# A change to a kernel

A Trainium2 kernel in raw Bass. Each change is traced through the code before it is run; then its result is given, and at the end why.

## The inputs

The reference program's inputs, by name, type and shape:

~~~text
x: float32 [64, 128, 128]
ctx_1024: float32 [64, 120, 128]
L0_xattn_Wq: float32 [128, 128]
L0_xattn_bq: float32 [128]
L0_xattn_Wk: float32 [128, 128]
L0_xattn_bk: float32 [128]
L0_xattn_Wv: float32 [128, 128]
L0_xattn_bv: float32 [128]
L0_ffn_router_w: float32 [8, 128]
L0_ffn_actor_w1: float32 [50, 128]
L0_ffn_actor_b1: float32 [50]
L0_ffn_actor_w2: float32 [6, 50]
L0_ffn_actor_b2: float32 [6]
L0_ffn_gate_w: float32 [8, 336, 128]
L0_ffn_up_w: float32 [8, 336, 128]
L0_ffn_down_w: float32 [8, 128, 336]
~~~

## The kernel

This version passes the check below. Parts that the changes do not touch are left out, as marked.

~~~python
from contextlib import ExitStack
import numpy as np
import concourse.bass as bass
from concourse import mybir
F32 = mybir.dt.float32
F16 = mybir.dt.float16
U32 = mybir.dt.uint32
ALU = mybir.AluOpType
ACT = mybir.ActivationFunctionType
AX = mybir.AxisListType
P = 128
BATCHES, CTX = 64, 120
BB = 4
NT = BB * P
NC = BB * CTX
BLOCKS = BATCHES // BB
EXPERTS, HIDDEN = 8, 336
ROWS = P // EXPERTS
TILES = HIDDEN // ROWS
ALL = BLOCKS * TILES
ACTOR, KMAX = 50, 6
EPS = 1e-5
GELU_C, GELU_A = 0.7978845608028654, 0.044715
SCALE = float(P) ** -0.5
TINY = 2.0 ** -126
TANH_TOP = 30.0
LEAD, LAG = 2, 3
LOOP_FIRST, LOOP_END, LAST_TURN = 4, 12, BLOCKS
G_BANKS, U_BANKS, RING, HRING = 2, 3, 3, 7
WARM = 9
HALF, LOGITS = 64, KMAX + EXPERTS
W_TOP = (2.0 ** 8, 2.0 ** 15, 2.0 ** 15)
H_SCALE = 2.0 ** -7
S_SCALE = 256.0
PART = TILES // 3
WEIGHT_PARTS = ((0, 0), (1, 0), (2, 0), (0, 1), (1, 1), (2, 1), (0, 2), (1, 2), (2, 2))
PREPARED = 3
HIGH_AT = {0: 3, 1: 4, 4: 5, 6: 6, 7: 7, 10: 8}
LOW_AT = {1: 3, 2: 4, 5: 5, 7: 6, 8: 7, 12: 8}
def program(nc, x, ctx_t, consts, consts16, gate_t, up_t, down_t, out):
    x_blocks = x.rearrange("(t b p) d -> t p b d", b=BB, p=P)
    out_blocks = out.rearrange("(t b p) d -> t p b d", b=BB, p=P)
    ctx_blocks = ctx_t.rearrange("p (t n) -> t p n", n=NC)
    with ExitStack() as stack:
        def sb(name, shape, dt=F32):
            return stack.enter_context(nc.sbuf_tensor(name, shape, dt))
        def sem(name):
            return stack.enter_context(nc.semaphore(name))
        bank = [stack.enter_context(nc.psum_tensor(f"bank{k}", [P, 512], F32)) for k in range(8)]
        gate_bank, up_bank, y_bank, x0, x1 = bank[0:2], bank[2:5], bank[5], bank[6], bank[7]
        consts_sb = sb("consts_sb", [P, consts.shape[1]])
        start = 0
        def const(width, rows=P):
            nonlocal start
            start += width
            return consts_sb[0:rows, start - width:start]
# ... lines 57 to 144 left out
        w_hi_done, w_lo_done, warm_ready = sem("w_hi_done"), sem("w_lo_done"), sem("warm_ready")
# ... lines 146 to 148 left out
        t1_done, xnt_ready, kp_done, kt_ready, vp_done, v_ready = (
            sem(n) for n in ("t1_done", "xnt_ready", "kp_done", "kt_ready", "vp_done", "v_ready"))
# ... lines 151 to 153 left out
        ln2_stats, ln2_mv, ln2_ve, ln2_less, ln2_rstd, ln2_shift, xn2_ready, t2_done, xn2t_ready = (
            sem(n) for n in ("ln2_stats", "ln2_mv", "ln2_ve", "ln2_less", "ln2_rstd", "ln2_shift", "xn2_ready",
                             "t2_done", "xn2t_ready"))
# ... lines 157 to 173 left out
        def wait(eng, s, value):
            if not isinstance(value, int) or value > 0:
                eng.wait_ge(s, value)
        def is_block(n):
            return not isinstance(n, int) or 0 <= n < BLOCKS
        def is_tile(n):
            return not isinstance(n, int) or 0 <= n < ALL
        def upto(n):
            return min(n + 1, BLOCKS) if isinstance(n, int) else n + 1
        def weight_part(n):
            k, c = WEIGHT_PARTS[n]
            return k, slice(c * PART * P, (c + 1) * PART * P)
        def turns(eng, turn):
            for t in range(LOOP_FIRST):
                turn(t, t % 2)
            with eng.Fori(LOOP_FIRST // 2, LOOP_END // 2) as i:
                turn(2 * i, 0)
                turn(2 * i + 1, 1)
            for t in range(LOOP_END, LAST_TURN + 1):
                turn(t, t % 2)
        block = stack.enter_context(nc.Block())
        @block.sync
        def _(sp):
            def load_x(n, par):
                wait(sp, x2_ready, n - 1)
                sp.dma_start(x_in[par][:], x_blocks[n]).then_inc(x_loaded[par], 16)
            def load_ctx(n, par):
                wait(sp, vp_done, n - 1)
                sp.dma_start(ctx_in[par][:], ctx_blocks[n]).then_inc(ctx_loaded[par], 16)
            def load_weights(k, w):
                for c in range(3):
                    cols = slice(c * PART * P, (c + 1) * PART * P)
                    sp.dma_start(raw[k][:, cols], w[:, cols]).then_inc(weights_in[3 * k + c], 16)
            load_x(0, 0)
            load_ctx(0, 0)
            load_x(1, 1)
            load_ctx(1, 1)
            load_weights(0, gate_t)
            load_weights(1, up_t)
            load_weights(2, down_t)
            for n in range(2, 4):
                load_ctx(n, n % 2)
                load_x(n, n % 2)
            def turn(t, par):
                if is_block(t + 4):
                    load_ctx(t + 4, par)
                    load_x(t + 4, par)
                if is_block(t - 1):
                    sp.wait_ge(out_ready, t)
                    sp.dma_start(out_blocks[t - 1], out_sb[1 - par][:]).then_inc(stored[1 - par], 16)
            turns(sp, turn)
            for par in range(2):
                sp.wait_ge(stored[par], 16 * (BLOCKS // 2))
        @block.tensor
        def _(pe):
            mm, transpose = nc.tensor.matmul, nc.tensor.transpose
            def turn_x(n, dst=x0):
                pe.wait_ge(xn_ready, n + 1)
                if dst is x0:
                    wait(pe, x2_ready, n)
                    wait(pe, bc_ready, upto(n - 2))
                for b in range(BB):
                    last = transpose(dst[:, b * P:(b + 1) * P], xn_nat[:, b, :], ident_sb)
                last.then_inc(t1_done, 1)
            def key_weights():
                pe.wait_ge(wq_chain, 3)
                mm(gate_bank[0][:, 0:P], wk_sb, wq_even[:], start=True, stop=True)
                mm(gate_bank[0][:, P:P + 1], wq_even[:], bk_col, start=True, stop=True).then_inc(key_done, 1)
            def energies(n, dst=x0):
                pe.wait_ge(xnt_ready, n + 1)
                pe.wait_ge(kt_ready, n + 1)
                for b in range(BB):
                    last = mm(dst[:, b * CTX:(b + 1) * CTX], xn_t[:, b * P:(b + 1) * P],
                              k_t[:, b * CTX:(b + 1) * CTX], start=True, stop=True)
                last.then_inc(e_done, 1)
            def values(n, par, dst=x0):
                pe.wait_ge(ctx_loaded[par], 8 * (n - par) + 16)
                if dst is x0:
                    pe.wait_ge(below_ready, n + 1)
                for b in range(BB):
                    last = mm(dst[0:CTX, b * P:(b + 1) * P], ctx_in[par][:, b * CTX:(b + 1) * CTX], wv_t,
                              start=True, stop=True)
                last.then_inc(vp_done, 1)
            def attend(n, dst=x0):
                pe.wait_ge(ptt_ready, n + 1)
                pe.wait_ge(v_ready, n + 1)
                for b in range(BB):
                    last = mm(dst[:, b * P:(b + 1) * P], probs_t[:, b * P:(b + 1) * P], v_sb[:, b * P:(b + 1) * P],
                              start=True, stop=True)
                last.then_inc(o_done, 1)
            def score_transposes(n):
                pe.wait_ge(s16_ready, n + 1)
                wait(pe, x2_ready, upto(n + 1))
                for b in range(BB):
                    last = transpose(x0[0:2 * EXPERTS, :].bitcast(F16)[:, b * P:(b + 1) * P], score16[:, b, :],
                                     ident16_sb)
                last.then_inc(st_done, 1)
            def score_broadcast(n):
                pe.wait_ge(st_ready, n + 1)
                mm(x0[:], sel_sb, score_t[:], start=True, stop=True).then_inc(bc_done, 1)
            def turn_x2(n):
                pe.wait_ge(xn2_ready, n + 1)
                wait(pe, kt_ready, upto(n + 1))
                wait(pe, out_ready, n - 2)
                for b in range(BB):
                    last = transpose(x1[:, b * P:(b + 1) * P], xn2_nat[:, b, :], ident_sb)
                last.then_inc(t2_done, 1)
            def actor_router(n):
                pe.wait_ge(xn2t_ready, n + 1)
                for odd in range(2):
                    tokens = xn2_t[:].rearrange("p (h s n) -> p s h n", h=2, s=2)[:, odd]
                    last = mm(x1[odd * HALF:(odd + 1) * HALF, 0:2 * P].rearrange("p (h n) -> p h n", h=2), ar_t, tokens,
                              start=True, stop=True)
                last.then_inc(ah_done, 1)
            def probs_transposes(n, dst=x1):
                pe.wait_ge(exp_done, n + 1)
                if dst is x1:
                    wait(pe, al_ready, upto(n - 1))
                if isinstance(n, int) and n < 2:
                    pe.wait_ge(kt_ready, n + 1)
                for b in range(BB):
                    last = transpose(dst[0:CTX, b * P:(b + 1) * P], probs[:, b, :], ident_sb)
                last.then_inc(pt_done, 1)
            def logits(n):
                pe.wait_ge(gelu_ready, n + 1)
                for h in range(2):
                    last = mm(x1[:, 2 * h * LOGITS:2 * (h + 1) * LOGITS], a_gelu2[:, h * P:(h + 1) * P], logits_sb,
                              start=True, stop=True)
                last.then_inc(al_done, 1)
            def result_transposes(n):
# ... lines 304 to 308 left out
                last.then_inc(yt_done, 1)
            def keys(n, par, dst=x1):
                pe.wait_ge(ctx_loaded[par], 8 * (n - par) + 16)
                if dst is x1:
                    wait(pe, out_ready, n - 3)
                    wait(pe, ptt_ready, n)
                    wait(pe, al_ready, n - 1)
                if isinstance(n, int) and n == 0:
                    pe.wait_ge(key_ready, 2)
                mm(dst[:, 0:NC], key_t[:], ctx_in[par][:], start=True, stop=True).then_inc(kp_done, 1)
            def split_product(dst, w, tile, hi, lo, start, stop):
                cols = slice(tile * P, (tile + 1) * P)
                mm(dst, w_hi[w][:, cols], lo, start=start, stop=False)
                mm(dst, w_lo[w][:, cols], hi, start=False, stop=False)
                return mm(dst, w_hi[w][:, cols], hi, start=False, stop=stop)
            def weights_turned(i, lo, hi):
                pe.wait_ge(w_max_ready, i + 1)
                if i == 0:
                    pe.wait_ge(key_ready, 2)
                else:
                    pe.wait_ge(v_ready, 2)
                transpose((gate_bank[0], y_bank)[i][0:hi - lo, 0:P], w_max[:, lo:hi], ident_sb).then_inc(w_turned, 1)
            def weights_spread(i, lo, hi):
                pe.wait_ge(w_top_ready, 2 * i + 2)
                mm((gate_bank[0], y_bank)[i][:, P:P + hi - lo], w_top[0:hi - lo, i * P:(i + 1) * P],
                   consts_sb[0:hi - lo, 0:hi - lo], start=True, stop=True).then_inc(w_spread, 1)
            def gate(t, par, j):
                n = TILES * t + j
                if isinstance(t, int) and t == 0 and j == 0:
                    pe.wait_ge(w_mul_ready, 1)
                if j == 0:
                    pe.wait_ge(hi_ready, t + 1)
                    pe.wait_ge(lo_ready, t + 1)
                if isinstance(t, int) and t == 0 and j % PART == 0:
                    pe.wait_ge(w_lo_done, 3 * (j // PART) + 1)
                wait(pe, silu_ready, n - G_BANKS + 1)
                split_product(gate_bank[(par + j) % G_BANKS][:], 0, j, xn_hi[par][:], xn_lo[par][:], True, True)\
                    .then_inc(gate_done, 1)
            def up(t, par, j):
                n = TILES * t + j
                if isinstance(t, int) and t == 0 and j % PART == 0:
                    pe.wait_ge(w_lo_done, 3 * (j // PART) + 2)
                if isinstance(t, int) and t == 0 and j < U_BANKS:
                    pe.wait_ge(x2_ready, 2)
                    pe.wait_ge(ptt_ready, 2)
                    pe.wait_ge(v_ready, 2)
                wait(pe, hid_lo_ready, n - U_BANKS + 1)
                split_product(up_bank[j % U_BANKS][:], 1, j, xn_hi[par][:], xn_lo[par][:], True, True)\
                    .then_inc(up_done, 1)
            def down(t, par, j):
                n = TILES * t + j
                if isinstance(t, int) and t == 0 and j % PART == 0:
                    pe.wait_ge(w_lo_done, 3 * (j // PART) + 3)
                pe.wait_ge(hid_lo_ready, n + 1)
                if isinstance(t, int) and t == 0 and j == 0:
                    pe.wait_ge(y_scale_ready, 1)
                if j == 0:
                    wait(pe, y_ready, t)
                split_product(y_bank[:], 2, j, hid_hi[j % HRING][:], hid_lo[j % HRING][:], j == 0, j == TILES - 1)\
                    .then_inc(down_done, 1)
            def turn(t, par):
                nxt = 1 - par
                for j in range(TILES):
                    if j == 1 and is_block(t + 1):
                        turn_x2(t + 1)
                    if j == 3 and is_block(t + 1):
                        actor_router(t + 1)
                    if j == 4 and is_block(t + 2):
                        turn_x(t + 2)
                    if j == 7 and is_block(t + 2):
                        energies(t + 2)
                    if j == 8 and is_block(t + 1):
                        logits(t + 1)
                    if j == 10 and is_block(t + 2):
                        values(t + 2, par)
                    if j == 12 and is_block(t + 2):
                        probs_transposes(t + 2)
                    if j == 14 and is_block(t + 2):
                        attend(t + 2)
                    if j == 15 and is_block(t - 1):
                        result_transposes(t - 1)
                    if j == 17 and is_block(t + 1):
                        score_transposes(t + 1)
                    if j == 18 and is_block(t + 3):
                        keys(t + 3, nxt)
                    if j == 19 and is_block(t + 1):
                        score_broadcast(t + 1)
                    if is_tile(TILES * t + j + LEAD):
                        if j + LEAD < TILES:
                            gate(t, par, j + LEAD)
                        else:
                            gate(t + 1, nxt, j + LEAD - TILES)
                    if is_tile(TILES * t + j):
                        up(t, par, j)
                    if is_tile(TILES * t + j - LAG):
                        if j >= LAG:
                            down(t, par, j - LAG)
                        else:
                            down(t - 1, nxt, j - LAG + TILES)
            pe.wait_ge(warm_ready, 1)
            for _ in range(WARM):
                mm(gate_bank[1][:], xn_hi[1][:, 0:P], xn_hi[1][:], start=True, stop=True)
            pe.wait_ge(consts_in, 16)
            pe.wait_ge(consts16_in, 16)
            key_weights()
            keys(0, 0)
            values(0, 0, up_bank[2])
            keys(1, 1, up_bank[1])
            turn_x(0)
            energies(0)
            values(1, 1, y_bank)
            probs_transposes(0)
            turn_x(1, up_bank[0])
            attend(0)
            energies(1, up_bank[0])
            weights_turned(0, 0, 2)
            weights_spread(0, 0, 2)
            turn_x2(0)
            probs_transposes(1, up_bank[1])
            actor_router(0)
            attend(1, up_bank[0])
            logits(0)
            gate(0, 0, 0)
            gate(0, 0, 1)
            weights_turned(1, 2, 3)
            weights_spread(1, 2, 3)
            score_transposes(0)
            score_broadcast(0)
            keys(2, 0)
            turns(pe, turn)
        @block.scalar
        def _(act):
            af = nc.scalar.activation
            def weight_high(n):
                k, cols = weight_part(n)
                act.wait_ge(w_mul_ready, 1 if k < 2 else 2)
                af(w_hi[k][:, cols], raw[k][:, cols], ACT.Copy, scale=w_mul[:, k:k + 1]).then_inc(w_hi_done, 1)
            def weight_sums(n):
                k, c = divmod(n, 3)
                cols = slice(c * PART * P, (c + 1) * PART * P)
                act.wait_ge(weights_in[n], 16)
                af(w_hi[k][:, cols], raw[k][:, cols], ACT.Abs, accum_out=w_abs[:, k, c:c + 1])\
                    .then_inc(w_sum_ready, 1)
            def norm1(n, par, lo, hi):
                act.wait_ge(ln1_shift, n + 1)
                wait(act, t1_done, n)
                for b in range(lo, hi):
                    last = af(xn_nat[:, b, :], x_in[par][:, b, :], ACT.Identity, bias=shift1[:, b:b + 1],
                              scale=rstd1[:, b:b + 1])
                if hi == BB:
                    last.then_inc(xn_ready, 1)
            def norm2(n, lo, hi):
                act.wait_ge(ln2_shift, n + 1)
                wait(act, t2_done, n)
                for b in range(lo, hi):
                    last = af(xn2_nat[:, b, :], x2_all[:, n, b, :], ACT.Identity, bias=shift2[:, b:b + 1],
                              scale=rstd2[:, b:b + 1])
                if hi == BB:
                    last.then_inc(xn2_ready, 1)
            def turned_x(n, src=x0):
                act.wait_ge(t1_done, n + 1)
                wait(act, e_done, n)
                af(xn_t[:], src[:], ACT.Identity, bias=ones_col[:]).then_inc(xnt_ready, 1)
            def turned_x2(n):
                act.wait_ge(t2_done, n + 1)
                wait(act, ah_done, n)
                wait(act, lo_ready, n)
                af(xn2_t[:], x1[:], ACT.Copy).then_inc(xn2t_ready, 1)
            def x2_high(n, par):
                act.wait_ge(xn2t_ready, n + 1)
                wait(act, up_done, TILES * (n - 1))
                af(xn_hi[par][:], xn2_t[:], ACT.Copy).then_inc(hi_ready, 1)
            def keys(n, src=x1):
                act.wait_ge(kp_done, n + 1)
                wait(act, e_done, n)
                af(k_t[:], src[:, 0:NC], ACT.Identity, bias=key_col[:]).then_inc(kt_ready, 1)
            def actor(n):
                act.wait_ge(ah_done, n + 1)
                wait(act, gelu_ready, n)
                af(a_sb[:], x1[:, 0:2 * P], ACT.Identity, bias=b1_col).then_inc(a_ready, 1)
            def square(n):
                act.wait_ge(a_ready, n + 1)
                af(x1[:, 0:2 * P], x1[:, 0:2 * P], ACT.Square, bias=b1_root[:], scale=sq_scale[:]).then_inc(sq_ready, 1)
            def tanh(n):
                act.wait_ge(arg_ready, n + 1)
                af(x1[:, 0:2 * P], x1[:, 0:2 * P], ACT.Tanh, bias=tanh_bias[:], scale=tanh_scale[:])\
                    .then_inc(tanh_ready, 1)
            def exps(n):
                act.wait_ge(below_ready, n + 1)
                wait(act, pt_done, n)
                wait(act, sum_ready, n)
                af(probs[:].rearrange("p b n -> p (b n)"), below[:], ACT.Exp).then_inc(exp_done, 1)
            def router_exps(n):
                act.wait_ge(rless_ready, n + 1)
                wait(act, prob_ready, n)
                af(route_exp[:], route_less[:], ACT.Exp).then_inc(rexp_ready, 1)
            def turned_probs(n, src=x1):
                act.wait_ge(pt_done, n + 1)
                wait(act, o_done, n)
                af(probs_t[:], src[0:CTX, :], ACT.Copy).then_inc(ptt_ready, 1)
            def score_copy(n):
                act.wait_ge(st_done, n + 1)
                wait(act, bc_done, n)
                af(score_t[:], x0[0:2 * EXPERTS, :].bitcast(F16)[:, 0:NT], ACT.Copy).then_inc(st_ready, 1)
            def score_spread(n, par):
                act.wait_ge(bc_done, n + 1)
                wait(act, weighted_ready, TILES * (n - 1))
                af(score_bc[par][:], x0[:], ACT.Copy, scale=1.0 / S_SCALE).then_inc(bc_ready, 1)
            def result_copy(n):
                act.wait_ge(down_done, TILES * (n + 1))
                wait(act, yt_done, n)
                if isinstance(n, int) and n == 0:
                    act.wait_ge(y_scale_ready, 1)
                af(y_sb[:], y_bank[:], ACT.Copy, scale=y_scale[:, 1:2]).then_inc(y_ready, 1)
            def high(t, j):
                n = TILES * t + j
                act.wait_ge(hid_ready, n + 1)
                wait(act, down_done, n - HRING + 1)
                af(hid_hi[j % HRING][:], up_bank[j % U_BANKS][:], ACT.Copy).then_inc(hid_hi_ready, 1)
            def gated(t, par, j):
                n = TILES * t + j
                act.wait_ge(gate_done, n + 1)
                wait(act, weighted_ready, n - RING + 1)
                af(silu[j % RING][:], gate_bank[(par + j) % G_BANKS][:], ACT.Silu, scale=silu_scale[:])\
                    .then_inc(silu_ready, 1)
            def turn(t, par):
                nxt = 1 - par
                for j in range(TILES):
# ... lines 537 to 559 left out
                    if j == 9 and (is_block(t + 1) or is_block(t + 2)):
                        nc.scalar.preload_act_table(ACT.Exp)
                        if is_block(t + 1):
                            router_exps(t + 1)
                        if is_block(t + 2):
                            exps(t + 2)
                        nc.scalar.preload_act_table(ACT.Silu)
                    if j == 12 and is_block(t + 2):
                        turned_probs(t + 2)
                    if j == 13 and is_block(t + 3):
                        norm1(t + 3, nxt, 0, 2)
                    if j == 14 and is_block(t + 3):
                        norm1(t + 3, nxt, 2, BB)
                    if j == 17 and is_block(t + 1):
                        score_copy(t + 1)
                    if j == 18 and is_block(t + 3):
                        keys(t + 3)
                    if j == 19 and is_block(t + 1):
                        score_spread(t + 1, nxt)
                    if j == 19 and is_block(t + 2):
                        norm2(t + 2, 0, 2)
                    if j == 20 and is_block(t + 2):
                        norm2(t + 2, 2, BB)
                    if isinstance(t, int) and t == 0 and j in HIGH_AT:
                        weight_high(HIGH_AT[j])
            act.dma_start(consts_sb[:], consts).then_inc(consts_in, 16)
            act.dma_start(consts16_sb[:], consts16).then_inc(consts16_in, 16)
            act.wait_ge(consts_in, 16)
            nc.scalar.preload_act_table(ACT.Exp)
            act.wait_ge(key_done, 1)
            af(key_t[:], gate_bank[0][:, 0:P], ACT.Copy, scale=SCALE).then_inc(key_ready, 1)
            af(key_col[:], gate_bank[0][:, P:P + 1], ACT.Copy, scale=SCALE).then_inc(key_ready, 1)
            act.wait_ge(key_ready, 2)
            act.wait_ge(setup_dve, 4)
            act.wait_ge(setup_pool, 8)
            keys(0)
            turned_x(0)
            norm1(1, 1, 0, 2)
            keys(1, up_bank[1])
            exps(0)
            norm1(1, 1, 2, BB)
            turned_probs(0)
            turned_x(1, up_bank[0])
            for n in range(3, 6):
                weight_sums(n)
            exps(1)
            weight_sums(6)
            turned_x2(0)
            x2_high(0, 0)
            turned_probs(1, up_bank[1])
            actor(0)
            square(0)
            tanh(0)
            weight_sums(7)
            router_exps(0)
            nc.scalar.preload_act_table(ACT.Silu)
            weight_high(0)
            weight_high(1)
            weight_sums(8)
            gated(0, 0, 0)
            gated(0, 0, 1)
            score_copy(0)
            score_spread(0, 0)
            norm2(1, 0, BB)
            norm1(2, 0, 0, BB)
            keys(2)
            weight_high(2)
            turns(act, turn)
        @block.gpsimd
        def _(pool):
            g = nc.gpsimd
            g.memset(xn_hi[1][:], 0.0).then_inc(warm_ready, 1)
            g.memset(eps_sb[:], EPS).then_inc(setup_pool, 1)
            g.memset(neg_half[:], -0.5).then_inc(setup_pool, 1)
            g.memset(neg_one[:], -1.0).then_inc(setup_pool, 1)
            g.memset(s_scale[:], S_SCALE).then_inc(setup_pool, 1)
# ... lines 636 to 640 left out
            def over(col, n):
                return col.unsqueeze(2).broadcast_to([P, BB, n])
            def rstd_1(n):
                pool.wait_ge(ln1_mv, n + 1)
                wait(pool, xn_ready, n)
                g.tensor_tensor(ve1[:], mv1[:, :, 1], eps_sb[:], ALU.add).then_inc(ln1_ve, 1)
                g.tensor_tensor(less1[:], mv1[:, :, 0], neg_one[:], ALU.mult).then_inc(ln1_less, 1)
                pool.wait_ge(ln1_ve, n + 1)
                g.tensor_tensor(rstd1[:], ve1[:], neg_half[:], ALU.pow).then_inc(ln1_rstd, 1)
                pool.wait_ge(ln1_rstd, n + 1)
                pool.wait_ge(ln1_less, n + 1)
                g.tensor_tensor(shift1[:], less1[:], rstd1[:], ALU.mult).then_inc(ln1_shift, 1)
            def rstd_2(n):
                pool.wait_ge(ln2_mv, n + 1)
                wait(pool, xn2_ready, n)
                g.tensor_tensor(ve2[:], mv2[:, :, 1], eps_sb[:], ALU.add).then_inc(ln2_ve, 1)
                g.tensor_tensor(less2[:], mv2[:, :, 0], neg_one[:], ALU.mult).then_inc(ln2_less, 1)
                pool.wait_ge(ln2_ve, n + 1)
                g.tensor_tensor(rstd2[:], ve2[:], neg_half[:], ALU.pow).then_inc(ln2_rstd, 1)
                pool.wait_ge(ln2_rstd, n + 1)
                pool.wait_ge(ln2_less, n + 1)
                g.tensor_tensor(shift2[:], less2[:], rstd2[:], ALU.mult).then_inc(ln2_shift, 1)
            def x2_low(n, par):
                pool.wait_ge(hi_ready, n + 1)
                g.tensor_tensor(xn_lo[par][:], xn2_t[:], xn_hi[par][:], ALU.subtract).then_inc(lo_ready, 1)
            def route_probs(n):
                pool.wait_ge(pinv_ready, n + 1)
                wait(pool, score_ready, n)
                g.tensor_tensor(prob[:], route_exp[:], over(p_inv[:], EXPERTS), ALU.mult).then_inc(prob_ready, 1)
                pool.wait_ge(prob_ready, n + 1)
                shape = [P, BB, EXPERTS, EXPERTS]
                g.tensor_tensor(apart[:], prob[:].unsqueeze(2).broadcast_to(shape),
                                prob[:].unsqueeze(3).broadcast_to(shape), ALU.subtract).then_inc(apart_ready, 1)
            def count_less(n):
                pool.wait_ge(almax_ready, n + 1)
                wait(pool, alfar_ready, n)
                g.tensor_tensor(al_less[:], actor_log[:], over(al_max[:], KMAX), ALU.subtract)\
                    .then_inc(alless_ready, 1)
            def count_places(n):
                pool.wait_ge(alfar_ready, n + 1)
                wait(pool, kmin_ready, n)
                g.tensor_tensor(al_cand[:], al_far[:], iota_sb.unsqueeze(1).broadcast_to([P, BB, KMAX]), ALU.add)\
                    .then_inc(cand_ready, 1)
            def rank_over(n):
                pool.wait_ge(rank_ready, n + 1)
                pool.wait_ge(kmin_ready, n + 1)
                wait(pool, score_ready, n)
                g.tensor_tensor(rank_less[:], rank[:], over(k_less1[:], EXPERTS), ALU.subtract).then_inc(over_ready, 1)
            def split_scores(n):
                pool.wait_ge(score_ready, n + 1)
                wait(pool, st_done, n)
                g.tensor_tensor(score16[:, :, 0:EXPERTS], score[:], s_scale[:], ALU.mult).then_inc(s16hi_ready, 1)
                g.tensor_tensor(score_up[:], score[:], s_scale[:], ALU.mult).then_inc(s16hi_ready, 1)
                pool.wait_ge(s16hi_ready, 2 * n + 2)
                g.tensor_tensor(score16[:, :, EXPERTS:], score_up[:], score16[:, :, 0:EXPERTS], ALU.subtract)\
                    .then_inc(s16_ready, 1)
            def weigh(t, par, j):
                n = TILES * t + j
                if j == 0:
                    pool.wait_ge(bc_ready, t + 1)
                pool.wait_ge(silu_ready, n + 1)
                wait(pool, hid_ready, n - RING + 1)
                g.tensor_tensor(weighted[j % RING][:], silu[j % RING][:], score_bc[par][:], ALU.mult)\
                    .then_inc(weighted_ready, 1)
            def turn(t, par):
                nxt = 1 - par
                for j in range(TILES):
                    if is_tile(TILES * t + j + 1):
                        if j + 1 < TILES:
                            weigh(t, par, j + 1)
                        else:
                            weigh(t + 1, nxt, 0)
                    if j == 2 and is_block(t + 3):
                        rstd_1(t + 3)
                    if j == 3 and is_block(t + 1):
                        x2_low(t + 1, nxt)
                    if j == 11 and is_block(t + 1):
                        route_probs(t + 1)
                    if j == 11 and is_block(t + 1):
                        count_less(t + 1)
                    if j == 12 and is_block(t + 1):
                        count_places(t + 1)
                    if j == 14 and is_block(t + 1):
                        rank_over(t + 1)
                    if j == 16 and is_block(t + 1):
                        split_scores(t + 1)
                    if j == 17 and is_block(t + 2):
                        rstd_2(t + 2)
            rstd_1(0)
            rstd_1(1)
            rstd_2(0)
            x2_low(0, 0)
            route_probs(0)
            count_less(0)
            count_places(0)
            rank_over(0)
            split_scores(0)
            rstd_2(1)
            rstd_1(2)
            weigh(0, 0, 0)
            turns(pool, turn)
        @block.vector
        def _(dve):
            v = nc.vector
            def weight_magnitude(n):
                k, c = divmod(n, 3)
                dve.wait_ge(weights_in[n], 16)
                v.tensor_reduce(w_abs[:, k, c:c + 1], raw[k][:, c * PART * P:(c + 1) * PART * P], AX.X, ALU.max,
                                apply_absolute_value=True).then_inc(w_stat, 1)
            def weight_tops(i, lo, hi):
                dve.wait_ge(w_stat, 3)
                dve.wait_ge(w_sum_ready, 3 * i + 3)
                v.tensor_reduce(w_max[:, lo:hi], w_abs[:, lo:hi, :], AX.X, ALU.max).then_inc(w_max_ready, 1)
            def weight_top(i, lo, hi):
                top_col, top = w_top_col[0:hi - lo, i:i + 1], w_top[0:hi - lo, i * P:(i + 1) * P]
                dve.wait_ge(w_turned, i + 1)
                v.tensor_reduce(top_col, (gate_bank[0], y_bank)[i][0:hi - lo, 0:P], AX.X, ALU.max)\
                    .then_inc(w_top_ready, 1)
                dve.wait_ge(w_top_ready, 2 * i + 1)
                v.tensor_scalar(top, w_one[0:hi - lo, :], top_col, None, ALU.mult).then_inc(w_top_ready, 1)
            def weight_scales(i, lo, hi):
                dve.wait_ge(w_spread, i + 1)
                v.tensor_scalar(w_pow[:, lo:hi], (gate_bank[0], y_bank)[i][:, P:P + hi - lo], 1e-30, None, ALU.max)\
                    .then_inc(w_chain, 1)
                dve.wait_ge(w_chain, 3 * i + 1)
                v.tensor_scalar(w_pow[:, lo:hi].bitcast(U32), w_pow[:, lo:hi].bitcast(U32), 0x7F800000, None,
                                ALU.bitwise_and).then_inc(w_chain, 1)
                dve.wait_ge(w_chain, 3 * i + 2)
                v.reciprocal(w_inv[:, lo:hi], w_pow[:, lo:hi]).then_inc(w_chain, 1)
                dve.wait_ge(w_chain, 3 * i + 3)
                if i == 0:
                    dve.wait_ge(setup_pool, 8)
                    v.tensor_scalar(silu_scale[:], w_pow[:, 0:1], 2 / W_TOP[0], None, ALU.mult)
                    v.tensor_scalar(h_scale[:], w_inv[:, 0:1], H_SCALE / 2, None, ALU.mult)
                    v.tensor_tensor(y_scale[:, 0:1], w_pow[:, 0:1], w_pow[:, 1:2], ALU.mult)
                v.tensor_tensor(w_mul[:, lo:hi], w_inv[:, lo:hi], w_half[:, lo:hi], ALU.mult).then_inc(w_mul_ready, 1)
            def result_scale():
                dve.wait_ge(w_mul_ready, 2)
                v.tensor_scalar(y_scale[:, 1:2], y_scale[:, 0:1], w_pow[:, 2:3],
                                8.0 / (W_TOP[1] * W_TOP[2] * H_SCALE), ALU.mult, ALU.mult).then_inc(y_scale_ready, 1)
            def weight_low(n):
                k, cols = weight_part(n)
                dve.wait_ge(w_hi_done, n + 1)
                v.scalar_tensor_tensor(w_lo[k][:, cols], raw[k][:, cols], w_mul[:, k:k + 1], w_hi[k][:, cols],
                                       ALU.mult, ALU.subtract).then_inc(w_lo_done, 1)
            def stats_1(n, par):
                dve.wait_ge(x_loaded[par], 8 * (n - par) + 16)
                wait(dve, ln1_mv, n)
                for b in range(BB):
                    last = v.bn_stats(stats1[:, b, :], x_in[par][:, b, :])
                last.then_inc(ln1_stats, 1)
            def aggregate_1_waits(n):
                dve.wait_ge(ln1_stats, n + 1)
                wait(dve, ln1_shift, n)
            def aggregate_1(n):
                for b in range(BB):
                    last = v.bn_aggr(mv1[:, b, :], stats1[:, b, :])
                last.then_inc(ln1_mv, 1)
            def stats_2_waits(n):
                dve.wait_ge(x2_ready, n + 1)
                wait(dve, ln2_mv, n)
            def stats_2(n):
                for b in range(BB):
                    last = v.bn_stats(stats2[:, b, :], x2_all[:, n, b, :])
                last.then_inc(ln2_stats, 1)
            def aggregate_2_waits(n):
                dve.wait_ge(ln2_stats, n + 1)
                wait(dve, ln2_shift, n)
            def aggregate_2(n):
                for b in range(BB):
                    last = v.bn_aggr(mv2[:, b, :], stats2[:, b, :])
                last.then_inc(ln2_mv, 1)
            def norm1(n, par):
                dve.wait_ge(ln1_rstd, n + 1)
                for b in range(BB):
                    last = v.tensor_scalar(xn_nat[:, b, :], x_in[par][:, b, :], mv1[:, b, 0:1], rstd1[:, b:b + 1],
                                           ALU.subtract, ALU.mult)
                last.then_inc(xn_ready, 1)
            def norm2(n):
                dve.wait_ge(ln2_rstd, n + 1)
                for b in range(BB):
                    last = v.tensor_scalar(xn2_nat[:, b, :], x2_all[:, n, b, :], mv2[:, b, 0:1], rstd2[:, b:b + 1],
                                           ALU.subtract, ALU.mult)
                last.then_inc(xn2_ready, 1)
            def row_max(n, src=x0):
                dve.wait_ge(e_done, n + 1)
                wait(dve, below_ready, n)
                v.tensor_reduce(row_top[:], src[:, 0:NC].rearrange("p (b n) -> p b n", b=BB), AX.X, ALU.max)\
                    .then_inc(top_ready, 1)
            def row_below(n, src=x0):
                dve.wait_ge(top_ready, n + 1)
                wait(dve, exp_done, n)
                v.tensor_tensor(below[:].rearrange("p (b n) -> p b n", b=BB),
                                src[:, 0:NC].rearrange("p (b n) -> p b n", b=BB),
                                row_top[:].unsqueeze(2).broadcast_to([P, BB, CTX]), ALU.subtract)\
                    .then_inc(below_ready, 1)
            def row_sum(n):
                dve.wait_ge(exp_done, n + 1)
                wait(dve, inv_ready, n)
                v.tensor_reduce(sums[:], probs[:], AX.X, ALU.add).then_inc(sum_ready, 1)
                dve.wait_ge(sum_ready, n + 1)
                wait(dve, x2_ready, n)
                v.reciprocal(inv_sum[:], sums[:]).then_inc(inv_ready, 1)
            def values(n, src=x0):
                dve.wait_ge(vp_done, n + 1)
                wait(dve, o_done, n)
                v.tensor_tensor(v_sb[:].rearrange("p (b d) -> p b d", b=BB),
                                src[0:CTX, :].rearrange("p (b d) -> p b d", b=BB),
                                bv_sb[0:CTX, :].unsqueeze(1).broadcast_to([CTX, BB, P]), ALU.add).then_inc(v_ready, 1)
            def residual(n, par, lo, hi, src=x0):
                dve.wait_ge(o_done, n + 1)
                dve.wait_ge(inv_ready, n + 1)
                for b in range(lo, hi):
                    last = v.scalar_tensor_tensor(x2_all[:, n, b, :], src[:, b * P:(b + 1) * P], inv_sum[:, b:b + 1],
                                                  x_in[par][:, b, :], ALU.mult, ALU.add)
                if hi == BB:
                    last.then_inc(x2_ready, 1)
            all_logits = x1[:, 0:BB * LOGITS].rearrange("p (b n) -> p b n", b=BB)
            actor_part, router_logits = all_logits[:, :, 0:KMAX], all_logits[:, :, KMAX:LOGITS]
            def router_less(n):
                dve.wait_ge(al_done, n + 1)
                wait(dve, rless_ready, n)
                v.tensor_reduce(route_max[:], router_logits, AX.X, ALU.max).then_inc(rmax_ready, 1)
                dve.wait_ge(rmax_ready, n + 1)
                wait(dve, rexp_ready, n)
                v.tensor_tensor(route_less[:], router_logits,
                                route_max[:].unsqueeze(2).broadcast_to([P, BB, EXPERTS]), ALU.subtract)\
                    .then_inc(rless_ready, 1)
            def actor_arg(n):
                dve.wait_ge(sq_ready, n + 1)
                v.scalar_tensor_tensor(x1[:, 0:2 * P], x1[:, 0:2 * P], 1.0, a_sb[:], ALU.add, ALU.mult)\
                    .then_inc(arg_ready, 1)
            def actor_gelu(n):
                dve.wait_ge(tanh_ready, n + 1)
                wait(dve, al_done, n)
                v.scalar_tensor_tensor(a_gelu2[:], x1[:, 0:2 * P], 1.0, a_sb[:], ALU.add, ALU.mult)\
                    .then_inc(gelu_ready, 1)
            def actor_logits(n):
                dve.wait_ge(al_done, n + 1)
                wait(dve, alless_ready, n)
                v.tensor_scalar(actor_log[:], actor_part, -60.0, 60.0, ALU.max, ALU.min).then_inc(al_ready, 1)
                dve.wait_ge(al_ready, n + 1)
                v.tensor_reduce(al_max[:], actor_log[:], AX.X, ALU.max).then_inc(almax_ready, 1)
            def router_sum(n):
                dve.wait_ge(rexp_ready, n + 1)
                wait(dve, pinv_ready, n)
                v.tensor_reduce(p_sum[:], route_exp[:], AX.X, ALU.add).then_inc(psum_ready, 1)
                dve.wait_ge(psum_ready, n + 1)
                wait(dve, prob_ready, n)
                v.reciprocal(p_inv[:], p_sum[:]).then_inc(pinv_ready, 1)
            def route_ahead(n):
                dve.wait_ge(apart_ready, n + 1)
                wait(dve, rank_ready, n)
                v.tensor_tensor(ahead[:], apart[:],
                                bound[:].unsqueeze(1).broadcast_to([P, BB, EXPERTS, EXPERTS]), ALU.is_ge)\
                    .then_inc(ahead_ready, 1)
            def route_rank(n):
                dve.wait_ge(ahead_ready, n + 1)
                wait(dve, over_ready, n)
                v.tensor_reduce(rank[:], ahead[:], AX.X, ALU.add).then_inc(rank_ready, 1)
            def count_far(n):
                dve.wait_ge(alless_ready, n + 1)
                wait(dve, cand_ready, n)
                v.tensor_scalar(al_far[:], al_less[:], 0.0, float(EXPERTS), ALU.is_lt, ALU.mult)\
                    .then_inc(alfar_ready, 1)
            def count_first(n):
                dve.wait_ge(cand_ready, n + 1)
                wait(dve, over_ready, n)
                v.tensor_reduce(k_less1[:], al_cand[:], AX.X, ALU.min).then_inc(kmin_ready, 1)
            def scores(n):
                dve.wait_ge(over_ready, n + 1)
                wait(dve, s16_ready, n)
                v.scalar_tensor_tensor(score[:], rank_less[:], 0.0, prob[:], ALU.is_le, ALU.mult)\
                    .then_inc(score_ready, 1)
            def result(n, par):
                dve.wait_ge(yt_done, n + 1)
                if not isinstance(n, int) or n >= 2:
                    dve.wait_ge(stored[par], 8 * (n - par))
                v.tensor_tensor(out_sb[par][:], x1[:].rearrange("p (b d) -> p b d", b=BB), x2_all[:, n, :, :],
                                ALU.add).then_inc(out_ready, 1)
# ... lines 921 to 931 left out
            def turn(t, par):
                nxt = 1 - par
                for j in range(TILES):
# ... lines 935 to 949 left out
                    if j == 11 and is_block(t + 2):
                        row_sum(t + 2)
                        values(t + 2)
                    if j == 12 and is_block(t + 1):
                        count_far(t + 1)
# ... lines 955 to 957 left out
                        count_first(t + 1)
                    if j == 14 and is_block(t + 2):
                        residual(t + 2, par, 0, 2)
                    if j == 15 and is_block(t + 1):
                        scores(t + 1)
                    if j == 15 and is_block(t + 2):
                        residual(t + 2, par, 2, BB)
                    if j == 17 and is_block(t - 1):
                        result(t - 1, nxt)
                    if isinstance(t, int) and t == 0 and j in LOW_AT:
                        weight_low(LOW_AT[j])
                    if is_tile(TILES * t + j):
                        hidden(t, j)
                    if j == 1 and is_block(t + 3):
                        aggregate_1_waits(t + 3)
                    if j == 15 and is_block(t + 2):
                        stats_2_waits(t + 2)
                    if j == 16 and is_block(t + 2):
                        aggregate_2_waits(t + 2)
                    if is_tile(TILES * t + j - 1):
                        if j >= 1:
                            low(t, j - 1)
# ... lines 980 to 985 left out
                    if j == 16 and is_block(t + 2):
                        aggregate_2(t + 2)
            stats_1(0, 0)
            aggregate_1_waits(0)
# ... lines 990 to 1010 left out
            row_below(0)
            values(0, up_bank[2])
            row_sum(0)
            weight_magnitude(1)
            residual(0, 0, 0, BB)
            stats_2_waits(0)
            stats_2(0)
            aggregate_2_waits(0)
            aggregate_2(0)
            weight_magnitude(2)
            row_max(1, up_bank[0])
            row_below(1, up_bank[0])
            norm2(0)
            weight_tops(0, 0, 2)
            weight_top(0, 0, 2)
            values(1, y_bank)
            row_sum(1)
            weight_scales(0, 0, 2)
            actor_arg(0)
            residual(1, 1, 0, BB, up_bank[0])
            actor_gelu(0)
            stats_2_waits(1)
            stats_2(1)
            router_less(0)
            actor_logits(0)
            router_sum(0)
            aggregate_2_waits(1)
            aggregate_2(1)
            weight_low(0)
            count_far(0)
            route_ahead(0)
            route_rank(0)
            count_first(0)
            weight_low(1)
            scores(0)
            weight_tops(1, 2, 3)
            weight_top(1, 2, 3)
            weight_scales(1, 2, 3)
            result_scale()
            stats_1(2, 0)
            aggregate_1_waits(2)
            aggregate_1(2)
            weight_low(2)
            turns(dve, turn)
def kernel(x, ctx_1024, L0_xattn_Wq, L0_xattn_bq, L0_xattn_Wk, L0_xattn_bk, L0_xattn_Wv, L0_xattn_bv,
           L0_ffn_router_w, L0_ffn_actor_w1, L0_ffn_actor_b1, L0_ffn_actor_w2, L0_ffn_actor_b2,
           L0_ffn_gate_w, L0_ffn_up_w, L0_ffn_down_w):
    import concourse.bacc as bacc
    from concourse.bass_utils import run_bass_kernel_spmd
    def units(w):
        w = np.asarray(w).reshape(EXPERTS, TILES, ROWS, P)
        return w.transpose(3, 1, 0, 2).reshape(P, TILES * P)
    down = np.asarray(L0_ffn_down_w).reshape(EXPERTS, P, TILES, ROWS).transpose(0, 3, 2, 1).reshape(P, TILES * P)
    col = np.arange(P)
    def rows(a, n=P):
# ... lines 1066 to 1101 left out
    args = [nc.dram_tensor(f"in_{n}", a.shape, mybir.dt.from_np(a.dtype), kind="ExternalInput").ap()
            for n, a in arrays.items()]
    args.append(nc.dram_tensor("out", (BATCHES * P, P), F32, kind="ExternalOutput").ap())
# ... lines 1105 to 1108 left out
~~~

## The check

Each version is built for the chip and then run in the instruction-level simulator with its race detector on. The run must end, and the outputs must be finite and agree with the reference within bounds. A version can fail by a data race, a semaphore race, a deadlock, NaN or inf, wrong values, a read of memory that it has not written, or a refusal by the build. The simulator fills memory that was never written with NaN and refuses most reads of bytes that still belong to an earlier tile.

## Change 1, to the kernel above

~~~diff
--- before.py
+++ after.py
@@ -33,10 +33,11 @@
 H_SCALE = 2.0 ** -7
 S_SCALE = 256.0
 PART = TILES // 3
-WEIGHT_PARTS = ((0, 0), (1, 0), (2, 0), (0, 1), (1, 1), (2, 1), (0, 2), (1, 2), (2, 2))
-PREPARED = 3
-HIGH_AT = {0: 3, 1: 4, 4: 5, 6: 6, 7: 7, 10: 8}
-LOW_AT = {1: 3, 2: 4, 5: 5, 7: 6, 8: 7, 12: 8}
+WEIGHT_PARTS = ((0, 0), (1, 0), (0, 1), (1, 1), (2, 0), (2, 1), (0, 2), (1, 2), (2, 2))
+PARTS_BEFORE = ((1, 3, 7), (2, 4, 8), (5, 6, 9))
+HIGH_AT = {0: 2, 3: 3, 6: 4, 7: 5, 10: 6, 11: 7, 14: 8}
+LOW_AT = {1: 2, 4: 3, 7: 4, 8: 5, 11: 6, 12: 7, 15: 8}
+FIRST_DOWN = 8
 def program(nc, x, ctx_t, consts, consts16, gate_t, up_t, down_t, out):
     x_blocks = x.rearrange("(t b p) d -> t p b d", b=BB, p=P)
     out_blocks = out.rearrange("(t b p) d -> t p b d", b=BB, p=P)
@@ -340,14 +341,14 @@
                     pe.wait_ge(hi_ready, t + 1)
                     pe.wait_ge(lo_ready, t + 1)
                 if isinstance(t, int) and t == 0 and j % PART == 0:
-                    pe.wait_ge(w_lo_done, 3 * (j // PART) + 1)
+                    pe.wait_ge(w_lo_done, PARTS_BEFORE[0][j // PART])
                 wait(pe, silu_ready, n - G_BANKS + 1)
                 split_product(gate_bank[(par + j) % G_BANKS][:], 0, j, xn_hi[par][:], xn_lo[par][:], True, True)\
                     .then_inc(gate_done, 1)
             def up(t, par, j):
                 n = TILES * t + j
                 if isinstance(t, int) and t == 0 and j % PART == 0:
-                    pe.wait_ge(w_lo_done, 3 * (j // PART) + 2)
+                    pe.wait_ge(w_lo_done, PARTS_BEFORE[1][j // PART])
                 if isinstance(t, int) and t == 0 and j < U_BANKS:
                     pe.wait_ge(x2_ready, 2)
                     pe.wait_ge(ptt_ready, 2)
@@ -358,7 +359,7 @@
             def down(t, par, j):
                 n = TILES * t + j
                 if isinstance(t, int) and t == 0 and j % PART == 0:
-                    pe.wait_ge(w_lo_done, 3 * (j // PART) + 3)
+                    pe.wait_ge(w_lo_done, PARTS_BEFORE[2][j // PART])
                 pe.wait_ge(hid_lo_ready, n + 1)
                 if isinstance(t, int) and t == 0 and j == 0:
                     pe.wait_ge(y_scale_ready, 1)
@@ -369,6 +370,10 @@
             def turn(t, par):
                 nxt = 1 - par
                 for j in range(TILES):
+                    if isinstance(t, int) and t == 0 and j == 2:
+                        weights_turned(1, 2, 3)
+                    if isinstance(t, int) and t == 0 and j == 4:
+                        weights_spread(1, 2, 3)
                     if j == 1 and is_block(t + 1):
                         turn_x2(t + 1)
                     if j == 3 and is_block(t + 1):
@@ -400,7 +405,11 @@
                             gate(t + 1, nxt, j + LEAD - TILES)
                     if is_tile(TILES * t + j):
                         up(t, par, j)
-                    if is_tile(TILES * t + j - LAG):
+                    if isinstance(t, int) and t == 0:
+                        for k in range(TILES):
+                            if j == max(FIRST_DOWN + k // 2, k + LAG):
+                                down(t, par, k)
+                    elif is_tile(TILES * t + j - LAG):
                         if j >= LAG:
                             down(t, par, j - LAG)
                         else:
@@ -421,17 +430,15 @@
             turn_x(1, up_bank[0])
             attend(0)
             energies(1, up_bank[0])
+            turn_x2(0)
             weights_turned(0, 0, 2)
+            probs_transposes(1, up_bank[1])
             weights_spread(0, 0, 2)
-            turn_x2(0)
-            probs_transposes(1, up_bank[1])
             actor_router(0)
             attend(1, up_bank[0])
             logits(0)
             gate(0, 0, 0)
             gate(0, 0, 1)
-            weights_turned(1, 2, 3)
-            weights_spread(1, 2, 3)
             score_transposes(0)
             score_broadcast(0)
             keys(2, 0)
@@ -580,6 +587,8 @@
                         norm2(t + 2, 0, 2)
                     if j == 20 and is_block(t + 2):
                         norm2(t + 2, 2, BB)
+                    if isinstance(t, int) and t == 0 and j == 0:
+                        keys(2)
                     if isinstance(t, int) and t == 0 and j in HIGH_AT:
                         weight_high(HIGH_AT[j])
             act.dma_start(consts_sb[:], consts).then_inc(consts_in, 16)
@@ -600,8 +609,9 @@
             norm1(1, 1, 2, BB)
             turned_probs(0)
             turned_x(1, up_bank[0])
-            for n in range(3, 6):
-                weight_sums(n)
+            weight_sums(3)
+            weight_sums(4)
+            weight_sums(5)
             exps(1)
             weight_sums(6)
             turned_x2(0)
@@ -610,20 +620,16 @@
             actor(0)
             square(0)
             tanh(0)
+            weight_high(0)
+            router_exps(0)
+            weight_high(1)
+            nc.scalar.preload_act_table(ACT.Silu)
             weight_sums(7)
-            router_exps(0)
-            nc.scalar.preload_act_table(ACT.Silu)
-            weight_high(0)
-            weight_high(1)
+            gated(0, 0, 0)
+            score_copy(0)
+            gated(0, 0, 1)
+            score_spread(0, 0)
             weight_sums(8)
-            gated(0, 0, 0)
-            gated(0, 0, 1)
-            score_copy(0)
-            score_spread(0, 0)
-            norm2(1, 0, BB)
-            norm1(2, 0, 0, BB)
-            keys(2)
-            weight_high(2)
             turns(act, turn)
         @block.gpsimd
         def _(pool):
@@ -730,12 +736,12 @@
             rstd_1(1)
             rstd_2(0)
             x2_low(0, 0)
+            rstd_2(1)
             route_probs(0)
             count_less(0)
             count_places(0)
             rank_over(0)
             split_scores(0)
-            rstd_2(1)
             rstd_1(2)
             weigh(0, 0, 0)
             turns(pool, turn)
@@ -812,12 +818,14 @@
                 last.then_inc(ln2_mv, 1)
             def norm1(n, par):
                 dve.wait_ge(ln1_rstd, n + 1)
+                wait(dve, t1_done, n)
                 for b in range(BB):
                     last = v.tensor_scalar(xn_nat[:, b, :], x_in[par][:, b, :], mv1[:, b, 0:1], rstd1[:, b:b + 1],
                                            ALU.subtract, ALU.mult)
                 last.then_inc(xn_ready, 1)
             def norm2(n):
                 dve.wait_ge(ln2_rstd, n + 1)
+                wait(dve, t2_done, n)
                 for b in range(BB):
                     last = v.tensor_scalar(xn2_nat[:, b, :], x2_all[:, n, b, :], mv2[:, b, 0:1], rstd2[:, b:b + 1],
                                            ALU.subtract, ALU.mult)
@@ -964,6 +972,13 @@
                         residual(t + 2, par, 2, BB)
                     if j == 17 and is_block(t - 1):
                         result(t - 1, nxt)
+                    if isinstance(t, int) and t == 0 and j == 1:
+                        weight_tops(1, 2, 3)
+                    if isinstance(t, int) and t == 0 and j == 3:
+                        weight_top(1, 2, 3)
+                    if isinstance(t, int) and t == 0 and j == 5:
+                        weight_scales(1, 2, 3)
+                        result_scale()
                     if isinstance(t, int) and t == 0 and j in LOW_AT:
                         weight_low(LOW_AT[j])
                     if is_tile(TILES * t + j):
@@ -1022,8 +1037,8 @@
             row_below(1, up_bank[0])
             norm2(0)
             weight_tops(0, 0, 2)
+            values(1, y_bank)
             weight_top(0, 0, 2)
-            values(1, y_bank)
             row_sum(1)
             weight_scales(0, 0, 2)
             actor_arg(0)
@@ -1031,26 +1046,23 @@
             actor_gelu(0)
             stats_2_waits(1)
             stats_2(1)
+            aggregate_2_waits(1)
+            aggregate_2(1)
             router_less(0)
             actor_logits(0)
             router_sum(0)
-            aggregate_2_waits(1)
-            aggregate_2(1)
             weight_low(0)
             count_far(0)
             route_ahead(0)
             route_rank(0)
             count_first(0)
-            weight_low(1)
             scores(0)
-            weight_tops(1, 2, 3)
-            weight_top(1, 2, 3)
-            weight_scales(1, 2, 3)
-            result_scale()
             stats_1(2, 0)
             aggregate_1_waits(2)
             aggregate_1(2)
-            weight_low(2)
+            weight_low(1)
+            norm2(1)
+            norm1(2, 0)
             turns(dve, turn)
 def kernel(x, ctx_1024, L0_xattn_Wq, L0_xattn_bq, L0_xattn_Wk, L0_xattn_bk, L0_xattn_Wv, L0_xattn_bv,
            L0_ffn_router_w, L0_ffn_actor_w1, L0_ffn_actor_b1, L0_ffn_actor_w2, L0_ffn_actor_b2,
~~~

### Trace

1. Hunks in order.
- Constants: `WEIGHT_PARTS` reordered; `PARTS_BEFORE`, `FIRST_DOWN` new; `HIGH_AT`/`LOW_AT` remapped; `PREPARED` deleted.
- `gate`/`up`/`down`: `w_lo_done` thresholds come from the table.
- PE turn: `weights_turned(1,2,3)` at t=0 j=2, `weights_spread(1,2,3)` at j=4 (`y_bank`); t=0 downs rescheduled.
- PE prologue: `turn_x2(0)` and `probs_transposes(1)` interleaved with the index-0 weight steps.
- ACT: `keys(2)` at t=0 j=0; prologue reordered; `norm2(1)`, `norm1(2)`, `weight_high(2)` leave it.
- Pool: `rstd_2(1)` earlier.
- DVE: `t1_done`/`t2_done` waits in norms; index-1 weight steps at j=1, 3, 5; prologue reordered; `norm2(1)`, `norm1(2,0)` added.

2. Do the thresholds match the new part order? Positions are gate 0, 2, 6, up 1, 3, 7, down 4, 5, 8. Adding one gives `((1, 3, 7), (2, 4, 8), (5, 6, 9))`, exactly the table. Prologue prepares parts 0 and 1; the maps cover 2 to 8 once each in increasing order on both engines, so `w_hi_done >= n+1` names the right part. Part 4 is the first with k=2, and `act.wait_ge(w_mul_ready, 1 if k < 2 else 2)` covers it.

3. Are all t=0 downs issued once? `j == max(FIRST_DOWN + k // 2, k + LAG)`: k=0,1 at 8; 2,3 at 9; 4,5 at 10; 6,7 at 11; 8,9 at 12; k=10 at max(13,13)=13; k=11 at 14; k=17 at 20. k=18 to 20 fall outside, and turn 1's j=0..2 issue `down(t - 1, nxt, j - LAG + TILES)` for 18, 19, 20. The order ascends, so start at k=0 and stop at k=20 remain right.

4. Can the index-1 scale chain cycle at t=0? DVE j=1 `weight_tops` needs `w_sum_ready` 6; sums 3 to 8 all precede ACT's turns. PE j=2 needs `w_max_ready` 2 from that. DVE j=3 needs `w_turned` 2. PE j=4 needs `w_top_ready` 4 from j=3. DVE j=5 needs `w_spread` 2. Reaching DVE j=5 needs hidden tiles up to 4, whose `up(4)` follows PE j=4's spread. Each step looks back, so the chain progresses.

5. Who else uses `y_bank`? `values(1, 1, y_bank)` is released by `pe.wait_ge(v_ready, 2)` before the transpose. The spread waits for both tops, so the DVE read is finished. The first down waits `y_scale_ready` 1; `result_scale` waits `w_mul_ready` 2, after `weight_scales(1)` read the bank. No access overlaps; the Trainium skill's PSUM page, which makes two engines on one bank and quadrant an error, is respected.

6. Do part waits run? Gate tile 7 is at PE j=5: needs part 2, ACT j=0 and DVE j=1. Up tile 7 at j=7: part 3, ACT j=3 and DVE j=4. Down 0 at j=8: part 4, ACT j=6 (w_mul from DVE j=5), DVE j=7. Gate 14 at j=12: part 6, ACT j=10, DVE j=11. Up 14 at j=14: part 7, DVE j=12. Down 7 at j=11: part 5, DVE j=8. Down 14 at j=17: part 8, DVE j=15. Every producer is earlier than its consumer.

7. Does delaying down 0 to j=8 choke the seven-slot ring? `high` has `wait(act, down_done, n - HRING + 1)`; `high(7)` needs one down. At PE j=8, ahead of it come `logits(1)`, `gate(10)` (silu 9, so gated(8)) and `up(8)` (`hid_lo_ready` 6, so low(5)). None needs `high(7)` directly. `high(8)` needs 2 downs (j=8), `high(9)` 3 (j=9), `high(10)` 4 (j=9), `high(11)` 5 (j=10): thereafter supply comes no later than use. `up(10)` needs low(7), after `high(7)`, already at j=10.

8. One route could still cycle: `logits(1)` waits `gelu_ready` 2, from `tanh(1)` on ACT. If `high(7)` were issued ahead of `tanh(1)`, PE and ACT would block each other. The ACT turn lines for both (turn, partly left out) are not printed. The printed side: `actor_router(1)` at j=3, logits at j=8, and DVE issues `low(t, j - 1)` in turn j. No printed line shows the cycle; this stays open as the smaller risk.

9. PE/ACT/DVE prologue. `turn_x2(0)` needs `xn2_ready` 1 (DVE `norm2(0)`, ahead of `weight_tops(0)`) and `kt_ready` 2 (ACT keys(1)). `weights_turned(0)` needs sums 3 to 5 on ACT, which need only DMAs. `probs_transposes(1)` needs exps(1), which needs `row_below(1)`, `pt_done` 1 and `sum_ready` 1, all earlier. DVE `values(1, y_bank)` needs `vp_done` 2 and `o_done` 1, both before. `weight_top(0)` follows PE's turned step. Then spread, scales, `attend(1)`, residual(1) follow without looking back.

10. ACT tail. `weight_high(0)` needs `w_mul_ready` 1, issued before DVE `actor_arg(0)`. `score_copy(0)` now precedes `gated(0,0,1)`: its source transposes need `s16_ready`, through DVE `scores(0)` and Pool, neither needing gated(1). PE's `gate(0,0,1)` waits on silu count 0. Copy between Exp and Silu is safe because the Trainium skill's ScalarE page puts copy in every table set; Silu is preloaded before `gated`. ACT writes junk to `w_hi[2]` in sums 6 to 8, before parts 4, 5, 8 overwrite it behind their wait for `w_mul_ready` 2, which follows `w_sum_ready` 6.

11. `keys(2)` at ACT j=0: does PE wait? `turn_x2(1)` at j=1 has `wait(pe, kt_ready, upto(n + 1))`, value 3, before overwriting x1. ACT j=0 needs gate(2), which is PE j=0. Energies(2) at j=7 wait `kt_ready` 3.

12. DVE `norm2(1)`: mean and rstd ready by `ln2_rstd` 2; Pool's `rstd_2(1)` needs `ln2_mv` 2, which DVE issues earlier. Destination `xn2_nat` was read by transpose 0, and `wait(dve, t2_done, n)` with n=1 closes it. Next, Pool's `rstd_2(2)` waits `xn2_ready` 2, so `rstd2` is not overwritten early; ACT's `norm2(2)` waits `t2_done` 2, which itself needs count 2. Increments from two engines thus stay ordered.

13. DVE `norm1(2,0)`: x_in[0] is covered by `stats_1(2)`'s `x_loaded` wait. `t1_done` 2 frees `xn_nat` and implies the second `xn_ready` increment, which is ACT's. `rstd_1(2)` sits after Pool `split_scores(0)`, whose scores precede on DVE. `load_x(4)` waits `x2_ready` 3, later on DVE. Without the new wait line the write would have raced; it is present.

14. Pool: `rstd_2(1)` ahead of `route_probs(0)` waits residual(1)'s statistics; DVE reaches `aggregate_2(1)` before `router_less(0)`, so nothing on the route blocks it. `xn2_ready` 1 is already met.

15. `PREPARED` is named nowhere in the printed code besides its definition; left-out lines cannot be judged. No new shapes or operands are introduced.

16. Forecast: no certain fault. The riskiest new access is DVE's write of `xn_nat`/`xn2_nat` from another engine than before, closed by the `t1_done`/`t2_done` waits. The remaining doubt is a deadlock around `high(7)` and `tanh(1)`, resting on unseen lines. A pass is expected.

Verdict before the run: it passes the check (chance of passing: 78 in 100).

### Result

The version passed the check. It also gave the right result on a Trainium2 chip.

## Why change 1 passed

A near version deadlocked:

~~~text
DeadlockException: Deadlock detected!
simulate(): machine quiescent with 20 timeline(s) still parked — deadlock:
  Core 0: ACT waits for PE, PE waits for ACT.
  The program has branches, so an instruction said to be still to come may never run.
  Core 0: ACT is stuck at I-3593 (EventSemaphore, just before kernel.py:539): gate_done (Sem197) is 3 and must be >= 4. PE I-299 (Matmult, kernel.py:324) would add 1, but comes 6 instructions after I-292, where PE is stuck; 206 more instructions would add to it.
  Core 0: PE is stuck at I-292 (Matmult, kernel.py:280): kt_ready (Sem143) is 2 and must be >= 3
~~~

From that version to this one:

~~~diff
--- before.py
+++ after.py
@@ -588,5 +588,5 @@
                     if j == 20 and is_block(t + 2):
                         norm2(t + 2, 2, BB)
-                    if isinstance(t, int) and t == 0 and j == 3:
+                    if isinstance(t, int) and t == 0 and j == 0:
                         keys(2)
                     if isinstance(t, int) and t == 0 and j in HIGH_AT:
~~~

The change moves ACT's `keys(2)`, the step that raises `kt_ready` to 3, from the prologue into turn 0. PE needs that count early. At j=1, `turn_x2(1)` executes `wait(pe, kt_ready, upto(n + 1))`, value 3, before it may overwrite x1. PE's `gate(t, par, j + LEAD)` for tile 3 stands behind that wait, in the same j=1.

ACT must therefore reach `keys(2)` before it waits on gate tile 3. The line that keeps this is `if isinstance(t, int) and t == 0 and j == 0:` above `keys(2)`. Its input is ready, because PE issues `keys(2, 0)` in the prologue.

The near version differs only in having `j == 3` there. Its message shows ACT waiting for `gate_done` >= 4 while it is 3, which is `gated` with n=3. PE is at I-292 with `kt_ready` 2 and 3 needed, and the gate matmul I-299 comes 6 instructions later. Each engine waits for the other.

The rule comes from the code and the message: an engine works through its stream in order, so a count needed at PE's j=1 cannot be produced behind an ACT wait on work that PE issues after its own wait for that count. ACT's exact position of `gated(3)` is in left-out lines, but the message places that wait ahead of the j=3 `keys(2)`.

The trace in hindsight. Step 11 decided it: it found `turn_x2(1)` waiting for `kt_ready` 3 and placed `keys(2)` no later than a need for gate tile 2. Its claim about what ACT j=0 needs rested on left-out lines.

Step 13 is false in "Without the new wait line the write would have raced". DVE runs `row_max(1, up_bank[0])` earlier, which waits `e_done` 2. `energies(1)` waits `xnt_ready` 2, which `turned_x(1)` sets after `t1_done` 2, so the write was already ordered (not run).

Step 8's open doubt about `high(7)` and `tanh(1)`, repeated in step 16, and step 15's doubt about `PREPARED` are settled by the pass. Step 16 names the norm writes as riskiest; the near version shows it was the place of `keys(2)`.

To carry over. When a step that raises a semaphore moves from a prologue into a loop turn, find the first wait for that count on the other engine and check that the moved step does not sit behind a wait for work issued after that point.
